# A change to a kernel

A Trainium2 kernel in raw Bass for eight cores. Each change is traced through the code before it is run; then its result is given, and at the end why.

## The inputs

From the reference program:

~~~python
kernel_name = 'mk_recurrent_d2_jaxref_1024_1cded3'
~~~

The reference program's inputs, by name, type and shape, before any split over the cores:

~~~text
L0_attn_x: float32 [8, 2048, 1024]
L0_attn_Wq: float32 [16, 64, 1024]
L0_attn_bq: float32 [16, 64]
L0_attn_Wk: float32 [16, 64, 1024]
L0_attn_bk: float32 [16, 64]
L0_attn_Wv: float32 [16, 64, 1024]
L0_attn_bv: float32 [16, 64]
L0_ffn_w_gate: float32 [2816, 1024]
L0_ffn_w_up: float32 [2816, 1024]
L0_ffn_w_down: float32 [1024, 2816]
L1_attn_norm_w: float32 [1024]
L1_attn_A_w: float32 [1024, 1024]
L1_attn_A_b: float32 [1024]
L1_attn_B_w: float32 [1024, 1024]
L1_attn_C_w: float32 [1024, 1024]
L1_attn_D_w: float32 [1024, 1024]
L1_attn_out_w: float32 [1024, 1024]
L1_attn_out_b: float32 [1024]
L1_ffn_norm_weight: float32 [1024]
L1_ffn_gate_w: float32 [8, 1024]
L1_ffn_w1: float32 [8, 2048, 1024]
L1_ffn_b1: float32 [8, 2048]
L1_ffn_w2: float32 [8, 1024, 2048]
L1_ffn_b2: float32 [8, 1024]
~~~

## The kernel

This version passes the check below. Parts that the changes do not touch are left out, as marked.

~~~python
# ... lines 1 to 3 stand in the diff
import concourse.mybir as mybir
from concourse.bass_types import AP
from concourse.bass_utils import run_bass_kernel_spmd
F32 = mybir.dt.float32
BF16 = mybir.dt.bfloat16
I32 = mybir.dt.int32
I16 = mybir.dt.int16
AF = mybir.ActivationFunctionType
ALU = mybir.AluOpType
AX = mybir.AxisListType
B, S, D = 8, 2048, 1024
NT = S // 128
ND = D // 128
H, HD = 16, 64
NP = H // 2
FFN_I = 2816
NI = FFN_I // 128
MOE_H = 2048
NE = 8
KB = 1024
SBUF_END = 229344
# ... lines 25 to 39 left out
class Prog:
    def __init__(self, which, eng, sems):
        null = _NullEng()
        self.which = which
# ... lines 44 to 53 left out
def run_block(nc, sems, narrative):
    with nc.Block() as block:
        @block.sync
        def _(e):
            narrative(Prog("sync", e, sems))
        @block.gpsimd
        def _(e):
            narrative(Prog("gpsimd", e, sems))
        @block.tensor
        def _(e):
            narrative(Prog("tensor", e, sems))
        @block.vector
        def _(e):
            narrative(Prog("vector", e, sems))
        @block.scalar
        def _(e):
            narrative(Prog("scalar", e, sems))
def alloc_sems(nc, names):
    return {n: nc.semaphore(n).__enter__() for n in names}
SEM_NAMES = ["sx0", "sx1", "sw0", "sw1", "sw2", "sw3", "gw0", "gw1", "gw2",
             "gw3", "gpd", "sac", "sb2", "ted", "ved", "sed", "std0", "std1",
# ... lines 75 to 81 stand in the diff
    def __init__(self, nc, pfx):
        self._nc = nc
        self._pfx = pfx
    def alloc_sbuf_tensor(self, name, shape, dtype, **kw):
        return self._nc.alloc_sbuf_tensor(self._pfx + name, shape, dtype, **kw)
# ... lines 87 to 96 left out
def strided_ap(t, offset, dims):
    b = t[:]
    return AP(b.tensor, b.offset + offset, [list(b.ap[0])] + [list(d) for d in dims])
def done_by(inst, ctr, n=1):
    inst.then_inc(ctr.h, n)
    return (ctr, ctr.bump(n))
def after(eng, *tokens):
    for t in tokens:
        if t is not None:
            eng.wait_ge(t[0].h, t[1])
def make_consts(nc):
    cur = [(nc.sbuf_base + 31) // 32 * 32]
    cs = {}
    def const(name, shape, dtype):
        size = 4 if dtype in (F32, I32) else 2
        for n in shape[1:]:
            size *= n
        cs[name] = nc.alloc_sbuf_tensor_at("k_" + name, shape, dtype, offset=cur[0])
        cur[0] += (size + 31) // 32 * 32
    W8 = NT * NE
    const("ident", [128, 128], BF16)
    const("identf", [128, 128], F32)
    const("negm", [128, 128], BF16)
# ... lines 120 to 126 stand in the diff
    const("nm0", [128, NT], F32)
    const("bst", [128, 4 * 12], F32)
    const("bs1", [128, 12], F32)
    const("rsum", [128, 8], F32)
    const("tri", [128, 128], BF16)
    const("ones", [128, 128], BF16)
    const("b1s", [128, 128], F32)
    const("abs", [128, ND], F32)
    const("nwa", [128, ND], F32)
# ... lines 136 to 152 left out
CAP = 640
NBLK = CAP // 128
SLOTS = NE * CAP
# ... lines 156 to 159 left out
def make_l1(nc, dram, pq, cs, big, pfx="e_"):
    x_h = dram["x1"]
# ... lines 162 to 168 left out
    ident, tri, ones, b1s, abs_ = (cs[n] for n in ("ident", "tri", "ones", "b1s", "abs"))
    nwa, nw2a, gwf, gws, rcs, zcol = (cs[n] for n in ("nwa", "nw2a", "gwf", "gws", "rcs",
                                                      "zcol"))
    mv, bst, rstd, c0, a1, c1, a2, c2, rq = (cs[n] for n in (
        "mv", "bs1", "rstd", "c0", "a1", "c1", "a2", "c2", "rq"))
    nn, sq, rr, lg, pw = (cs[n] for n in ("nn", "sq", "rr", "lg", "pw"))
# ... lines 175 to 177 left out
    def place(name, shape, dtype, off):
        return nc.alloc_sbuf_tensor_at(pfx + name, shape, dtype, offset=off)
# ... lines 180 to 199 left out
    def gate_set(tag, goff, woff):
        gs = {}
# ... lines 202 to 216 left out
    xt2 = [place(f"xt2{i}", [128, D], F32, zTa + i * 4 * KB) for i in range(4)]
# ... lines 218 to 230 left out
    def start(p, bank, fb_free, bufs, k_nw2, k_id, k_pw):
        V, A, T, G, Y = p.ve, p.se, p.te, p.gp, p.sy
        zb, zTt, tb, xr, nw2b = (bufs[n] for n in ("zb", "zTt", "tb", "xr", "nw2b"))
# ... lines 234 to 317 left out
        l1 = L1()
        l1.norm = norm
        l1.rest = lambda k_gu, k_dn, k_xst, k_fill: rest(
            p, k_gu, k_dn, k_xst, k_fill, k_con, k_tri, k_id, k_t, k_tst, k_zst, k_lg)
        return l1
    def rest(p, k_gu, k_dn, k_xst, k_fill, k_con, k_tri, k_id, k_t, k_tst, k_zst, k_lg):
        V, A, T, G, Y = p.ve, p.se, p.te, p.gp, p.sy
# ... lines 325 to 347 left out
        def load_piece():
# ... lines 349 to 365 left out
            piece_tok[k] = done_by(G.dma_start(out=d_, in_=s_), sem, 16)
# ... lines 367 to 370 left out
        def prep_abcd(nk, gs, extra=None):
# ... lines 372 to 405 left out
        k_m = done_by(V.tensor_tensor(msk[:], oh1[:], oh2[:], ALU.add), p.ved)
# ... lines 407 to 454 left out
        k_g = {n: {} for n in "abcd"}
        n_ch = [0]
        k_hT = {}
        carry = {}
        def abcd(nk, gs, meanwhile=None):
# ... lines 460 to 648 left out
        def gate_tile(tc, ks):
# ... lines 650 to 652 left out
            k = done_by(A.activation(g_, g_, AF.Identity, bias=c0[:, tc:tc + 1],
                                     scale=rstd[:, tc:tc + 1]), p.sed)
# ... lines 655 to 692 left out
        def load_x(tc):
            if tc < NT:
                after(Y, k_ab if tc == 0 else None, k_x2f.get(tc - 4))
                k_x2[tc] = done_by(Y.dma_start(
                    out=xt2[tc % 4][:], in_=x_h.ap()[tc * 128:(tc + 1) * 128, :]),
                    p.xts[tc % 4], 16)
        for tc in range(3):
            load_x(tc)
        for tc in range(NT):
# ... lines 702 to 704 left out
            k_n = done_by(A.activation(ot[r][:], xt2[r][:], AF.Identity,
                                       bias=c0[:, tc:tc + 1], scale=rstd[:, tc:tc + 1]),
# ... lines 707 to 722 left out
            k_m = done_by(V.tensor_tensor(ot[r][:], ot[r][:], gy[:, tc * D:(tc + 1) * D],
# ... lines 724 to 733 left out
MAGIC = 4194304.0
def make_l0(nc, dram, pq, psum, cs, big, new_l1, pfx="a_"):
    x_h = dram["x"]
    s0_h = dram["s0"]
    x1_h = dram["x1"]
    wg_h = dram["wg_img"]
    wd_h = dram["wd_img"]
# ... lines 741 to 747 stand in the diff
    xn_at = w_at + 48 * KB
    k_at = xn_at + 16 * KB
    q_at = k_at + 32 * KB
    v_at = q_at + 16 * KB
    zone = v_at + NP * NT * 130 * 2
    wT = place("wT", [128, ND * 3 * D], BF16, w_at)
    xnT = [place(f"xnT{i}", [128, ND * 512], BF16, xn_at + i * 8 * KB) for i in range(2)]
    kT = place("kT", [128, NP * S], BF16, k_at)
    qT = [place(f"qT{i}", [128, NP * 512], BF16, q_at + i * 8 * KB) for i in range(2)]
# ... lines 757 to 760 left out
    xt = place("xt", [128, D], F32, zone + 12 * KB)
# ... lines 762 to 764 left out
    xf = [place(f"xf{i}", [128, D], F32, zone + 4 * i * KB) for i in range(3)] + [xt]
    HW = FFN_I // 2
    qz = zone + 26 * KB
    qb = [place(f"qb{i}", [128, HW], F32, qz + i * HW * 4) for i in range(3)]
    cq = [place(f"cq{i}", [128, HW], BF16, qz + 3 * HW * 4 + i * HW * 2) for i in range(3)]
# ... lines 770 to 776 stand in the diff
    nw2b = place("nw2b", [128, D], F32, w_at + 140 * KB)
    sb = place("sb", [128, D], F32, zone)
    gb = place("gb", [128, D], F32, zone + 4 * KB)
    xr = place("xr", [128, D], F32, zone + 8 * KB)
    zTt = [place(f"zTt{i}", [128, D], BF16, zone + (12 + 2 * i) * KB) for i in range(2)]
    zb = place("zb", [128, D], BF16, zone + 16 * KB)
    tb = place("tb", [128, D], BF16, zone + 18 * KB)
    hqT = place("hqT", [128, FFN_I], BF16, zone + 20 * KB)
    def b3(ap, w):
        return AP(ap.tensor, ap.offset, [list(ap.ap[0]), list(ap.ap[1]), [0, w]])
    def narrative(p):
        V, A, T, G, Y = p.ve, p.se, p.te, p.gp, p.sy
# ... lines 789 to 816 stand in the diff
            V.bn_stats(s6[:, 6:12], buf[:, 512:1024])
            V.drain()
            V.bn_aggr(mv0[:, 2 * i:2 * i + 2], s6)
# ... lines 820 to 826 stand in the diff
            after(V, k)
            k_st[i] = done_by(V.scalar_tensor_tensor(
                nm0[:, i:i + 1], mv0[:, 2 * i:2 * i + 1], -1.0, rs0[:, i:i + 1],
                ALU.mult, ALU.mult), p.ved)
        fb = [0]
        fb_free = {}
        def bank():
            b = 6 + fb[0] % 2
            fb[0] += 1
            after(T, fb_free.get(b))
            return b
        k_xnT = {}
        k_q = {}
        k_k = {}
        k_v = {}
# ... lines 842 to 851 stand in the diff
                              p.sed)
        def turn_tile(i):
# ... lines 854 to 890 stand in the diff
                                xnT[c % 2][:, j * 512:(j + 1) * 512],
                                start=(j == 0), stop=(j == ND - 1))
# ... lines 893 to 900 stand in the diff
                fb_free[b] = k_q[c, hp] = done_by(A.activation(
                    dst[:, hp * 512:(hp + 1) * 512], pq[b], AF.Identity,
                    bias=bqs[:, hp:hp + 1], scale=0.125), p.sed)
            else:
                fb_free[b] = k_k[c, hp] = done_by(A.activation(
                    dst[:, hp * S + c * 512: hp * S + (c + 1) * 512], pq[b], AF.Identity,
                    bias=bks[:, hp:hp + 1], scale=1.0), p.sed)
            yield
# ... lines 909 to 915 stand in the diff
                                start=(j == 0), stop=(j == ND - 1))
                if j % 2 == 1 and j < ND - 1:
                    yield
            k = done_by(inst, p.ted)
            chunk_done[c] = k
            after(V, k, k_bv if (c, t4) == (0, 0) else None)
            src = AP(pq[b].tensor, pq[b].offset,
                     [list(pq[b].ap[0]), [128, 4], [64, 2], [1, 64]])
            bv = strided_ap(bvb, vh * 512, [[128, 4], [64, 2], [1, 64]])
            dst = strided_ap(vsb, vh * 4 * NT * 130 + tc * 130,
                             [[NT * 130, 4], [65, 2], [1, 64]])
# ... lines 927 to 938 stand in the diff
        def step():
            if cur[1] is None:
                if urgent:
                    cur[0], cur[1] = urgent.pop(0)
                elif tasks:
                    cur[0], cur[1] = tasks.pop(0)
                else:
                    return False
            if next(cur[1], "end") == "end":
                done.add(cur[0])
                cur[1] = None
                return step()
            return True
        def need(tags):
            while not all(t in done for t in tags):
                if not step():
                    assert all(t in done for t in tags), tags
        k_row = {}
        k_cfree = {}
        k_qfree = {}
        def quant_v(src_done, sl, w):
            q_, s_ = qb[sl][:, 0:w], sc[sl]
            nb = w // 16
            s_, r_ = s_[:, 0:nb], s_[:, nb:2 * nb]
            r3 = q_.rearrange("p (b w) -> p b w", w=16)
            after(V, src_done, k_qfree.get(sl))
            V.tensor_reduce(s_.rearrange("p (b o) -> p b o", o=1), r3,
                            axis=AX.X, op=ALU.max, apply_absolute_value=True)
            V.drain()
            yield
            V.tensor_scalar(s_, s_, 1.0 / 6.0, 1e-12, ALU.mult, ALU.max)
# ... lines 970 to 994 stand in the diff
            after(G, k)
# ... lines 996 to 1001 stand in the diff
                units.append((dram["wgu"].ap()[w * FFN_I + i * 128: w * FFN_I + (i + 1) * 128, :],
                              D, wg_h.ap()[:, (2 * i + w) * D:(2 * i + w + 1) * D]))
        for d in range(8):
            for c0, cw in ((0, 1024), (1024, 1024), (2048, 768)):
                units.append((dram["wd"].ap()[d * 128:(d + 1) * 128, c0:c0 + cw], cw,
                              wd_h.ap()[:, d * FFN_I + c0: d * FFN_I + c0 + cw]))
        k_img = {}
        def load_unit(u):
            if u < len(units):
                src, w, _ = units[u]
                after(Y, k_qfree.get(u % 3))
                k_row[u] = done_by(Y.dma_start(out=qb[u % 3][:, 0:w], in_=src),
                                   p.wls[u % 3], 16)
        k_wtr = {}
        def turn_unit(u, k):
            _, w, dst = units[u]
            b = bank()
            bk = pq[b].bitcast(BF16)
            after(T, k)
            for j in range(w // 128):
                inst = T.transpose(bk[:, j * 128:(j + 1) * 128],
                                   cq[u % 3][:, j * 128:(j + 1) * 128], ident[:])
                if j == 3:
                    yield
            k_cfree[u % 3] = done_by(inst, p.ted)
            o_ = wst[u % 2][:, 0:w]
            if u % 2:
                after(A, k_cfree[u % 3], k_img.get(u - 2))
                fb_free[b] = k = done_by(A.activation(o_, bk[:, 0:w], AF.Identity, scale=1.0),
                                         p.sed)
            else:
                after(V, k_cfree[u % 3], k_img.get(u - 2))
                fb_free[b] = k = done_by(V.tensor_copy(o_, bk[:, 0:w]), p.ved)
            after(Y, k)
            k_img[u] = done_by(Y.dma_start(out=dst, in_=o_), p.wss[u % 2], 16)
            yield
# ... lines 1038 to 1068 stand in the diff
                try:
                    next(g)
# ... lines 1071 to 1110 stand in the diff
        k_sf = {}
        k_so = {}
        n_so = [0]
        pend_s = []
        loops = [(qt, hp, kc) for qt in range(4) for hp in range(NP)
                 for kc in range(4 * qt + 4)]
        last_of_qt = {qt: max(i for i, l in enumerate(loops) if l[0] == qt)
                      for qt in range(4)}
        def s_half(qt, hp, hf, k):
            b = bank()
            after(T, k)
            for tt in range(2):
                for h in range(2):
                    o0 = (tt * 2 + h) * 65
# ... lines 1125 to 1151 left out
        def av(u):
            qt, hp, kc = loops[u]
            nkc = 4 * qt + 4
            off = max(0, kc - 4 * qt) * 128
            after(T, k_exp[u], k_ev.get("po") if kc == 0 else None)
            for h in range(2):
                o0 = hp * NT * 130 + kc * 130 + h * 65
# ... lines 1159 to 1162 left out
            if kc == nkc - 1:
# ... lines 1164 to 1166 left out
                k_ev["po"] = k = done_by(A.activation(sT[:], psum[0:65, 2048:3072],
                                                      AF.Identity, scale=1.0), p.sed)
                for hf in range(2):
                    urgent.append((("s", qt, hp, hf), s_half(qt, hp, hf, k)))
        k_wg = {}
        slices = [(0, 4), (4, 4), (8, 3), (11, 4), (15, 4), (19, 3)]
        img_next = [0]
# ... lines 1174 to 1187 stand in the diff
            off = max(0, kc - 4 * qt) * 128
            b = 2 * (u % 2)
            if kc == 0:
                tags = [("q", qt, hp)]
                for c in range(qt + 1):
                    tags.append(("k", c, hp))
                    tags += [("v", c, hp // 4, t4) for t4 in range(4)]
                need(tags)
# ... lines 1196 to 1204 left out
            if diag:
                for h in range(2):
                    inst = T.matmul(pq[b + h][:, off:off + 128], ident[:], negm[:],
                                    start=False, stop=True)
            k_qk[u] = qk_last[qt] = done_by(inst, p.ted)
            if kc == nkc - 1:
                qk_hp[qt, hp] = k_qk[u]
            after(A, k_qk[u], k_av.get(u - 3))
            pb = pq[b]
            k_exp[u] = done_by(A.activation(
# ... lines 1215 to 1231 stand in the diff
                while img_next[0] < 4 and ("w", 2 * sum(slices[img_next[0]]) - 1) in done:
                    load_slice(img_next[0], chunk_done[3])
                    img_next[0] += 1
                if img_next[0] == 4 and hp >= 3 and ("w", 2 * sum(slices[4]) - 1) in done:
                    load_slice(4, qk_hp[3, 2])
                    img_next[0] = 5
                if img_next[0] == 5 and hp >= 6 and ("w", 2 * sum(slices[5]) - 1) in done:
                    load_slice(5, qk_hp[3, 5])
                    img_next[0] = 6
        av(len(loops) - 1)
        quant_steps(10 ** 6 - 1)
# ... lines 1243 to 1246 left out
        k_attn = k_av[len(loops) - 1]
        n_u = len(units)
        after(Y, k_attn, qk_last[3], k_img[n_u - 1], k_img[n_u - 2])
        k_wd = done_by(Y.dma_start(out=wd[:], in_=wd_h.ap()), p.wdl, 16)
        k_s0 = [k_so[n_so[0] - 1], k_so[n_so[0] - 2]]
        k_nw2 = done_by(Y.dma_start(out=nw2b[:],
# ... lines 1253 to 1260 stand in the diff
        k_hq = {}
        k_hT = {}
        k_dn = {}
        k_gu = {}
        k_x1l = {}
        k_sl = {}
        k_x1 = {}
        k_x1f = {}
        k_sg = {}
# ... lines 1270 to 1291 stand in the diff
            after(T, k_xq[t])
            for j in range(ND):
# ... lines 1294 to 1300 stand in the diff
            i0, n = slices[s]
            w = n * 128
            b = 2 * (s % 2)
            hf = s // 3
            after(T, k_xqT[t], k_wg[s] if t == 0 else None)
            for half in range(2):
                after(T, k_h.get((half, s % 2)))
                for j in range(ND):
                    inst = T.matmul(pq[b + half][:, 0:w], xqT[t % 2][:, j * 128:(j + 1) * 128],
                                    strided_ap(wg, (2 * i0 + half) * D + j * 128,
                                               [[2 * D, n], [1, 128]]),
                                    start=(j == 0), stop=(j == ND - 1))
                k = done_by(inst, p.ted)
                if half == 0:
                    after(A, k, k_qfree.get(hf) if s % 3 == 0 else None)
                    o0 = (i0 - 11 * hf) * 128
                    d_ = qb[hf][:, o0:o0 + w]
                    k_h[0, s % 2] = k_s = done_by(A.activation(d_, pq[b][:, 0:w], AF.Silu),
                                                  p.sed)
            k_gu[t] = k
# ... lines 1321 to 1344 stand in the diff
            k_sl[t] = done_by(Y.dma_start(out=sb[:], in_=s0_h.ap()[t * 128:(t + 1) * 128, :]),
                              p.sls, 16)
            after(Y, k_x1f.get(t - 2), k_xst.get(t - 2))
# ... lines 1348 to 1426 stand in the diff
    p.ve.bn_stats(stt[:, 0:6], xtile[:, 0:512])
    p.ve.bn_stats(stt[:, 6:12], xtile[:, 512:1024])
# ... lines 1429 to 1445 left out
    inst = p.se.activation(xn_out, xtile, AF.Identity,
                           bias=stt[:, 12:13], scale=stt[:, 15:16])
    if out2 is not None:
        inst = p.se.activation(out2, xtile, AF.Identity,
                               bias=stt[:, 12:13], scale=stt[:, 15:16])
    return inst
def make_l1_attn(nc, dram, pq, pfx="c_"):
    x_h = dram["x1"]
# ... lines 1454 to 1462 left out
    xt = [nc.alloc_sbuf_tensor(f"xt{i}", [128, D], F32) for i in range(2)]
# ... lines 1464 to 1476 left out
    ident = nc.alloc_sbuf_tensor("ident_s", [128, 128], BF16)
    stats = nc.alloc_sbuf_tensor("stats", [128, 32], F32)
# ... lines 1479 to 1485 left out
    def narrative(p):
        p.gp.dma_start(out=ident[:], in_=id_h.ap()).then_inc(p.gpd.h, 16)
# ... lines 1488 to 1505 left out
        for (dst, row) in ((nwb, nwr), (obb, obr)):
            for vh in range(2):
# ... lines 1508 to 1515 left out
                p.se.activation(dst[:, vh * 512:(vh + 1) * 512], bank[:],
                                AF.Identity, scale=1.0).then_inc(p.sed.h, 1)
# ... lines 1518 to 1526 left out
        for i in range(NT):
# ... lines 1528 to 1538 left out
            _emit_layernorm(p, xn1t[sl][:], xt[sl][:], stt).then_inc(p.sed.h, 1)
# ... lines 1540 to 1566 left out
            p.se.activation(xn2b[sl][:], tmp[:], AF.Identity,
                            scale=stt[:, 2:3]).then_inc(p.sed.h, 1)
# ... lines 1569 to 1594 left out
        for nk in range(ND):
# ... lines 1596 to 1608 left out
            for w in range(4):
                for ch in range(4):
# ... lines 1611 to 1628 left out
                    elif w == 1:
                        p.se.activation(gb_[:, ch * 512:(ch + 1) * 512], bank[:],
                                        AF.Identity, scale=1.0).then_inc(p.sed.h, 1)
# ... lines 1632 to 1703 left out
def make_l1_ffn(nc, dram, pq, pfx="d_"):
    x_h = dram["x1"]
# ... lines 1706 to 1717 left out
    xt = [nc.alloc_sbuf_tensor(f"xt{i}", [128, D], F32) for i in range(2)]
    tmp = nc.alloc_sbuf_tensor("tmp", [128, D], F32)
    tb = [nc.alloc_sbuf_tensor(f"tb{i}", [128, D], BF16) for i in range(2)]
# ... lines 1721 to 1726 left out
    b1s = nc.alloc_sbuf_tensor("b1s", [128, 128], F32)
# ... lines 1728 to 1732 left out
    ident = nc.alloc_sbuf_tensor("ident_s", [128, 128], BF16)
    stats = nc.alloc_sbuf_tensor("stats", [128, 32], F32)
# ... lines 1735 to 1742 left out
    def narrative(p):
        p.gp.dma_start(out=ident[:], in_=id_h.ap()).then_inc(p.gpd.h, 16)
# ... lines 1745 to 1762 left out
        for vh in range(2):
# ... lines 1764 to 1769 left out
            p.se.activation(nwb[:, vh * 512:(vh + 1) * 512], bank[:],
                            AF.Identity, scale=1.0).then_inc(p.sed.h, 1)
# ... lines 1772 to 1777 left out
        for i in range(NT):
# ... lines 1779 to 1811 left out
            p.se.activation(tb[sl][:], tmp[:], AF.Identity,
                            scale=stt[:, 2:3]).then_inc(p.sed.h, 1)
# ... lines 1814 to 1833 left out
        for tc in range(NT):
# ... lines 1835 to 1846 left out
            p.se.activation(gl[:, tc * NE:(tc + 1) * NE], bank[:, 0:NE],
                            AF.Identity, scale=1.0).then_inc(p.sed.h, 1)
# ... lines 1849 to 1888 left out
        for e in range(NE):
# ... lines 1890 to 1917 left out
            for vh in range(2):
# ... lines 1919 to 1923 left out
                p.se.activation(b2b[:, vh * 512:(vh + 1) * 512], bank[:],
                                AF.Identity, scale=1.0).then_inc(p.sed.h, 1)
# ... lines 1926 to 2057 left out
    dram = {}
    for n, sh in _EXT_INPUTS:
        dram[n] = nc.dram_tensor(n, sh, F32, kind="ExternalInput")
    for n, sh in _INTERNALS:
        dram[n] = nc.dram_tensor(n, sh, F32, kind="Internal")
    for n, sh in _INTERNALS_BF:
        dram[n] = nc.dram_tensor(n, sh, BF16, kind="Internal")
    dram["out"] = nc.dram_tensor("out", [S, D], F32, kind="ExternalOutput")
    psum = nc.alloc_psum_tensor("psum", [128, 4096], F32)
    pq = [psum[:, 512 * i:512 * (i + 1)] for i in range(8)]
# ... lines 2068 to 2073 left out
    cs, big = make_consts(nc)
# ... lines 2075 to 2077 left out
        l1, k_gu, k_dn, k_xst, k_fill = layer0(p)
# ... lines 2079 to 2094 left out
    bk = np.asarray(inputs["L0_attn_bk"], dtype=np.float32).reshape(H * HD)
# ... lines 2096 to 2160 left out
~~~

## The check

Each version is built for the chip and then run in the instruction-level simulator with its race detector on. The run must end, and the outputs must be finite and agree with the reference within bounds. A version can fail by a data race, a semaphore race, a deadlock, NaN or inf, wrong values, a read of memory that it has not written, or a refusal by the build. The simulator fills memory that was never written with NaN and refuses most reads of bytes that still belong to an earlier tile. The race detector takes semaphore waits and drains, with what follows from them, as order. Queue order serves between TensorE's matmuls and transposes, except in the row-tile case below; on another engine it does not order a compute instruction's write after an earlier compute instruction's read, whatever the distance. It also counts as data races, when nothing orders them, two engines on one PSUM bank and 32-partition quadrant, reads included; two matmuls from different row tiles of one tiling mode into one bank and quadrant; and two Pool instructions in which different Q7 cores both read or both write the same 16 partitions, the cores being counted from each operand's start partition. A wait on an engine's compute instruction covers its earlier compute instructions. Most reads of SBUF or PSUM bytes last written under another tensor's name are refused, padding included.

## Change 1, to the kernel above

~~~diff
--- before.py
+++ after.py
@@ -1,3 +1,4 @@
+import itertools
 import numpy as np
 import ml_dtypes
 import concourse.bass as bass
@@ -75,7 +76,7 @@
              "stx0", "stx1", "pod", "scs", "zfs", "lxc", "bvs", "xls", "sls",
              "wdl", "tls", "zls", "zst", "tst", "tris", "obrs", "ows"]
 SEM_GROUPS = {"rings": 8, "wfs": 3, "xts": 8, "xrs": 3, "b2s": 2, "oss": 2, "gas": 4,
-              "fin": 4, "wqs": 6, "lxs": 5, "lxg": 4, "wls": 3, "wss": 2, "sos": 2, "wgs": 6,
+              "fin": 4, "wqs": 10, "lxs": 5, "lxg": 4, "wls": 3, "wss": 2, "sos": 2, "wgs": 6,
               "x1l": 2, "x1w": 2}
 SEM_NAMES += [f"{g}{i}" for g, n in SEM_GROUPS.items() for i in range(n)]
 class _NSWrap:
@@ -120,7 +121,6 @@
     const("bqs", [128, ND], F32)
     const("bks", [128, ND], F32)
     const("mv0", [128, 2 * NT], F32)
-    const("ckb", [128, 1], F32)
     const("ve0", [128, NT], F32)
     const("pw", [128, 4], F32)
     const("rs0", [128, NT], F32)
@@ -741,7 +741,7 @@
     def place(name, shape, dtype, off):
         return nc.alloc_sbuf_tensor_at(pfx + name, shape, dtype, offset=off)
     ident, identf, negm = cs["ident"], cs["identf"], cs["negm"]
-    ckb, ve0, pw = cs["ckb"], cs["ve0"], cs["pw"]
+    ve0, pw = cs["ve0"], cs["pw"]
     bqs, bks = cs["bqs"], cs["bks"]
     mv0, rs0, nm0, bst, rsum = cs["mv0"], cs["rs0"], cs["nm0"], cs["bst"], cs["rsum"]
     w_at = big
@@ -770,7 +770,9 @@
     sz = qz + 18 * HW
     sc = [place(f"sc{i}", [128, 2 * (HW // 16)], F32, sz + i * 704) for i in range(3)]
     xqT = [place(f"xqT{i}", [128, D], BF16, sz + 3 * 704 + i * 2 * KB) for i in range(2)]
-    assert sz + 3 * 704 + 4 * KB <= SBUF_END, sz + 3 * 704 + 4 * KB
+    xt2 = place("xt2", [128, D], F32, sz + 3 * 704)
+    zt = place("zt", [128, 512], BF16, sz + 3 * 704 + 4 * KB)
+    assert sz + 3 * 704 + 5 * KB <= SBUF_END, sz + 3 * 704 + 5 * KB
     wg = place("wg", [128, 2 * NI * D], BF16, w_at)
     wd = place("wd", [128, 8 * FFN_I], BF16, w_at + 88 * KB)
     x1t = [place(f"x1t{i}", [128, D], F32, w_at + (132 + 4 * i) * KB) for i in range(2)]
@@ -789,28 +791,40 @@
         for t, h in ((ident, "ident"), (negm, "negm")):
             k_id = done_by(G.dma_start(out=t[:], in_=dram[h].ap()), p.gpd, 16)
         k_w = {}
-        for i, (n, col) in enumerate((("q0", 0), ("k0", D), ("v0", 2 * D), ("q1", 512),
-                                      ("k1", D + 512), ("v1", 2 * D + 512))):
-            k_w[n] = done_by(G.dma_start(
-                out=wT[:].rearrange("p (j c) -> p j c", j=ND)[:, :, col:col + 512],
+        pieces = [("q", 0, 0, 256), ("k", 0, D, 256), ("v", 0, 2 * D, 512),
+                  ("q", 1, 256, 256), ("k", 1, D + 256, 256),
+                  ("q", 2, 512, 256), ("k", 2, D + 512, 256), ("v", 1, 2 * D + 512, 512),
+                  ("q", 3, 768, 256), ("k", 3, D + 768, 256)]
+        for i, (n, g, col, w) in enumerate(pieces):
+            k_w[n, g] = done_by(G.dma_start(
+                out=wT[:].rearrange("p (j c) -> p j c", j=ND)[:, :, col:col + w],
                 in_=dram["wqkvT"].ap().rearrange("(j p) c -> p j c", p=128)
-                [:, :, col:col + 512]), p.wqs[i], 16)
-            if n == "v0":
+                [:, :, col:col + w]), p.wqs[i], 16)
+            if (n, g) == ("v", 0):
                 k_bv = done_by(G.dma_start(
                     out=bvb[:], in_=dram["bv_row"].ap().partition_broadcast(128)),
                     p.bvs, 16)
         k_ld = {}
+        k_xf = {}
+        def x_buf(i):
+            return i if i < 4 else 3 + (i + 1) % 2
+        def load_x(i):
+            n = x_buf(i)
+            if i >= 5:
+                after(Y, k_xf[i - 2])
+            k_ld[i] = done_by(Y.dma_start(out=(xf + [xt2])[n][:],
+                                          in_=x_h.ap()[i * 128:(i + 1) * 128, :]), p.lxs[n], 16)
         for i in range(4):
-            k_ld[i] = done_by(Y.dma_start(out=xf[i][:], in_=x_h.ap()[i * 128:(i + 1) * 128, :]),
-                              p.lxs[i], 16)
+            load_x(i)
         for t, h in ((bqs, "bq_act"), (bks, "bk_act"), (identf, "ident")):
             k_con = done_by(Y.dma_start(out=t[:], in_=dram[h].ap()), p.lxc, 16)
+        load_x(4)
         k_one = done_by(V.memset(strided_ap(vsb, 64, [[65, 2 * NP * NT], [1, 1]]), 1.0), p.ved)
         V.memset(pw[:, 0:3], -0.5)
-        V.memset(pw[:, 3:4], 0.5)
-        k_ckb = done_by(V.memset(ckb[:], 1.2 * MAGIC), p.ved)
+        k_pw = done_by(V.memset(pw[:, 3:4], 0.5), p.ved)
         k_st = {}
-        def bn(i, buf):
+        def bn(i):
+            buf = (xf + [xt2])[x_buf(i)]
             after(V, k_ld[i])
             s6 = bst[:, (i % 4) * 12:(i % 4) * 12 + 12]
             V.bn_stats(s6[:, 0:6], buf[:, 0:512])
@@ -820,7 +834,7 @@
             V.drain()
             k = done_by(V.tensor_scalar(ve0[:, i:i + 1], mv0[:, 2 * i + 1:2 * i + 2], 1e-5,
                                         None, ALU.add), p.ved)
-            after(G, k, k_ckb)
+            after(G, k, k_pw)
             k = done_by(G.tensor_tensor(rs0[:, i:i + 1], ve0[:, i:i + 1], pw[:, 0:1],
                                         ALU.pow), p.pod)
             yield
@@ -842,10 +856,10 @@
         k_qk = {}
         qk_last = {}
         k_tr = {}
-        k_xf = {}
         chunk_done = {}
         done = set()
-        def norm_tile(i, buf):
+        def norm_tile(i):
+            buf = (xf + [xt2])[x_buf(i)]
             after(A, k_ld[i], k_st[i], k_tr.get(i - 2))
             k_xf[i] = done_by(A.activation(xnb[i % 2][:], buf[:], AF.Identity,
                                            bias=nm0[:, i:i + 1], scale=rs0[:, i:i + 1]),
@@ -854,37 +868,24 @@
             c = i // 4
             b = bank()
             bk = pq[b].bitcast(BF16)
+            assert c < 2 or all(tag in done for tag, _ in chunk_tasks(c - 2))
             after(T, k_xf[i], k_id if i == 0 else None)
             for j in range(ND):
                 inst = T.transpose(bk[:, j * 128:(j + 1) * 128],
                                    xnb[i % 2][:, j * 128:(j + 1) * 128], ident[:])
+                if j == 3:
+                    yield
             k_tr[i] = done_by(inst, p.ted)
             after(V, k_tr[i], chunk_done.get(c - 2))
             fb_free[b] = k_xnT[c] = done_by(V.tensor_copy(
                 strided_ap(xnT[c % 2], (i % 4) * 128, [[512, ND], [1, 128]]),
                 bk.rearrange("p (j c) -> p j c", j=ND)), p.ved)
-        def load_xt(i):
-            after(Y, k_xf[i - 1])
-            k_ld[i] = done_by(Y.dma_start(out=xt[:], in_=x_h.ap()[i * 128:(i + 1) * 128, :]),
-                              p.lxs[4], 16)
-        def norm_chunk(c):
-            for i in range(4 * c, 4 * c + 4):
-                load_xt(i)
-                yield
-                g = bn(i, xt)
-                next(g)
-                yield
-                yield
-                next(g, None)
-                norm_tile(i, xt)
-                yield
-                yield
-                turn_tile(i)
-                yield
+            yield
         def qk_group(which, c, hp):
             b = bank()
+            assert c == 0 or all(("x", i) in done for i in range(4 * c, 4 * c + 4))
             base, dst = (0, qT[c % 2]) if which == "q" else (D, kT)
-            after(T, k_w[which + str(hp // 4)], k_xnT[c])
+            after(T, k_w[which, hp // 2], k_xnT[c])
             for j in range(ND):
                 inst = T.matmul(pq[b], wT[:, j * 3 * D + base + hp * 128:
                                           j * 3 * D + base + hp * 128 + 128],
@@ -893,8 +894,7 @@
                 if j % 2 == 1 and j < ND - 1:
                     yield
             k = done_by(inst, p.ted)
-            if hp == NP - 1:
-                chunk_done[c] = k
+            chunk_done[c] = k
             after(A, k, k_con)
             if which == "q":
                 after(A, qk_last.get(c - 2))
@@ -909,7 +909,8 @@
         def v_group(c, vh, t4):
             tc = 4 * c + t4
             b = bank()
-            after(T, k_w["v" + str(vh)], k_xnT[c])
+            assert c == 0 or all(("x", i) in done for i in range(4 * c, 4 * c + 4))
+            after(T, k_w["v", vh], k_xnT[c])
             for j in range(ND):
                 inst = T.matmul(pq[b], xnT[c % 2][:, j * 512 + t4 * 128: j * 512 + t4 * 128 + 128],
                                 wT[:, j * 3 * D + 2 * D + vh * 512: j * 3 * D + 2 * D + vh * 512 + 512],
@@ -927,12 +928,14 @@
             fb_free[b] = k_v[c, vh] = done_by(V.tensor_tensor(dst, src, bv, ALU.add), p.ved)
             yield
         def chunk_tasks(c):
-            for half in range(2):
-                for w in "qk":
-                    for hp in range(4 * half, 4 * half + 4):
+            def qk(*hps):
+                for hp in hps:
+                    for w in "qk":
                         yield (w, c, hp), qk_group(w, c, hp)
+            def v(vh):
                 for t4 in range(4):
-                    yield ("v", c, half, t4), v_group(c, half, t4)
+                    yield ("v", c, vh, t4), v_group(c, vh, t4)
+            return itertools.chain(qk(0), v(0), qk(1, 2, 3), v(1), qk(4, 5, 6, 7))
         urgent = []
         tasks = []
         cur = [None, None]
@@ -970,25 +973,17 @@
             V.drain()
             V.reciprocal(r_, s_)
             V.drain()
-            yield
             return done_by(V.tensor_tensor(r3, r3, b3(r_, 16), ALU.mult), p.ved)
-        def quant_c(k, sl, w, on_scalar):
-            q_, c_ = qb[sl][:, 0:w], cq[sl][:, 0:w]
-            if on_scalar:
-                after(A, k, k_cfree.get(sl))
-                k = done_by(A.activation(c_, q_, AF.Square, scale=831.9), p.sed)
-                after(A, k)
-                return done_by(A.activation(c_, c_, AF.Identity, bias=ckb[:], scale=1.0), p.sed)
-            after(V, k, k_cfree.get(sl))
-            hi = q_.bitcast(I16)
-            hi = AP(hi.tensor, hi.offset + 1, [list(hi.ap[0]), [2, w]])
-            V.tensor_scalar(c_.bitcast(I16), hi, 0x7F80, None, ALU.bitwise_and)
-            V.drain()
-            return done_by(V.tensor_scalar(c_, c_, 1.0, 1.5 * MAGIC, ALU.max, ALU.mult), p.ved)
+        def quant_c(k, sl, w):
+            after(A, k, k_cfree.get(sl))
+            return done_by(A.activation(cq[sl][:, 0:w], qb[sl][:, 0:w], AF.Abs, scale=MAGIC),
+                           p.sed)
         def quant_g(k, sl, w):
             q_, c_, s_ = qb[sl][:, 0:w], cq[sl][:, 0:w], sc[sl][:, 0:w // 16]
             r3 = q_.rearrange("p (b w) -> p b w", w=16)
             after(V, k)
+            V.tensor_scalar(c_, c_, 1.5 * MAGIC, None, ALU.max)
+            V.drain()
             k = done_by(V.tensor_tensor(q_, q_, c_, ALU.add), p.ved)
             after(G, k)
             k = done_by(G.tensor_tensor(q_, q_, c_, ALU.subtract), p.pod)
@@ -996,6 +991,17 @@
             k_qfree[sl] = k = done_by(G.tensor_tensor(
                 c_.rearrange("p (b w) -> p b w", w=16), r3, b3(s_, 16), ALU.mult), p.pod)
             return k
+        k_xq = {}
+        def x_load(t):
+            if t < NT:
+                after(Y, k_qfree.get(2))
+                k_ld[t] = done_by(Y.dma_start(out=qb[2][:, 0:D],
+                                              in_=x_h.ap()[t * 128:(t + 1) * 128, :]),
+                                  p.xls, 16)
+        def x_norm(t):
+            after(A, k_ld[t])
+            k_xf[t] = done_by(A.activation(qb[2][:, 0:D], qb[2][:, 0:D], AF.Identity,
+                                           bias=nm0[:, t:t + 1], scale=rs0[:, t:t + 1]), p.sed)
         units = []
         for i in range(NI):
             for w in range(2):
@@ -1038,31 +1044,42 @@
         def quant_units():
             load_unit(0)
             load_unit(1)
-            k_c = {}
             k_m = {}
             for u in range(len(units) + 1):
-                g = iter(())
                 if u < len(units):
                     w = units[u][1]
                     g = quant_v(k_row[u], u % 3, w)
                     next(g)
-                    yield
-                    next(g)
-                if u >= 1:
-                    k_m[u - 1] = quant_g(k_c[u - 1], (u - 1) % 3, units[u - 1][1])
-                load_unit(u + 2)
-                if u >= 2:
-                    urgent.append((("w", u - 2), turn_unit(u - 2, k_m[u - 2])))
                 yield
                 if u < len(units):
                     k = finish(g)
-                    yield
+                yield
+                load_unit(u + 2)
+                yield
+                if u >= 1:
+                    urgent.append((("w", u - 1), turn_unit(u - 1, k_m[u - 1])))
+                if u < len(units):
                     if u >= 3:
                         need([("w", u - 3)])
-                    k_c[u] = quant_c(k, u % 3, w, on_scalar=(u % 3 != 0))
-                    yield
-            u = len(units) - 1
-            urgent.append((("w", u), turn_unit(u, k_m[u])))
+                    k = quant_c(k, u % 3, w)
+                yield
+                if u < len(units):
+                    k_m[u] = quant_g(k, u % 3, w)
+                yield
+            x_load(0)
+            yield
+            yield
+            x_norm(0)
+            yield
+            g = quant_v(k_xf[0], 2, D)
+            next(g)
+            yield
+            k = finish(g)
+            yield
+            k = quant_c(k, 2, D)
+            yield
+            k_xq[0] = quant_g(k, 2, D)
+            x_load(1)
             yield
         def finish(g):
             while True:
@@ -1071,40 +1088,51 @@
                 except StopIteration as e:
                     return e.value
         quant = quant_units()
-        q_total = len(units) * 4 + 2
+        q_total = len(units) * 5 + 13
         q_done = [0]
         def quant_steps(n):
             while q_done[0] < n:
                 q_done[0] += 1
                 if next(quant, "end") == "end":
                     q_done[0] = 10 ** 6
-        gs = [bn(i, xf[i]) for i in range(4)]
-        for i in range(4):
-            next(gs[i])
+        gs = [bn(i) for i in range(4)]
+        for i in range(5):
+            if i < 4:
+                next(gs[i])
             if i:
                 next(gs[i - 1], None)
-                norm_tile(i - 1, xf[i - 1])
-                turn_tile(i - 1)
-        next(gs[3], None)
-        norm_tile(3, xf[3])
-        turn_tile(3)
+                norm_tile(i - 1)
+                for _ in turn_tile(i - 1):
+                    pass
         after(T, k_con)
-        first = list(chunk_tasks(0))
-        for n, (tag, t) in enumerate(first[:12]):
-            tasks.append((tag, t))
-            need([tag])
-            quant_steps(n)
-        tasks.extend(first[12:])
-        for c in range(1, 4):
-            tasks.append((("n", c), norm_chunk(c)))
+        load_x(5)
+        for c in range(4):
             tasks.extend(chunk_tasks(c))
-        k_zero = done_by(G.memset(xqT[0][:], 0.0), p.pod)
-        after(Y, k_zero)
-        z_ = xqT[0][:]
-        k_fill = done_by(Y.dma_start(
-            out=dram["xs"].ap().rearrange("(p r) d -> p r d", p=128),
-            in_=AP(z_.tensor, z_.offset, [list(z_.ap[0]), [0, SLOTS // 128], [1, D]])),
-            p.zfs, 16)
+        need([t[0] for t in tasks[:6]])
+        aux = {}
+        gn = {}
+        def x_event(u, what, i):
+            aux.setdefault(u, []).append((what, i))
+        for c, u0, gap, a1_, a2_ in ((1, 1, 5, 2, 4), (2, 36, 8, 3, 6), (3, 100, 10, 4, 8)):
+            for n in range(4):
+                i, u = 4 * c + n, u0 + gap * n
+                if i > 5:
+                    x_event(u - gap - gap // 2 + 4, "load", i)
+                x_event(u, "stats", i)
+                x_event(u + a1_, "norm", i)
+                x_event(u + a2_, "turn", i)
+        def aux_steps(u):
+            for what, i in aux.get(u, ()):
+                if what == "load":
+                    load_x(i)
+                elif what == "stats":
+                    gn[i] = bn(i)
+                    next(gn[i])
+                elif what == "norm":
+                    next(gn[i], None)
+                    norm_tile(i)
+                else:
+                    urgent.append((("x", i), turn_tile(i)))
         k_exp = {}
         k_av = {}
         k_ev = {}
@@ -1174,14 +1202,19 @@
         def load_slice(s, k_room):
             i0, n = slices[s]
             us = [u for u in range(2 * i0, 2 * (i0 + n))]
-            after(Y, k_room, k_img[us[-1]], k_img[us[-2]])
-            k_wg[s] = done_by(Y.dma_start(
+            after(A, k_room, k_img[us[-1]], k_img[us[-2]])
+            k_wg[s] = done_by(A.dma_start(
                 out=wg[:, 2 * i0 * D: 2 * (i0 + n) * D],
                 in_=wg_h.ap()[:, 2 * i0 * D: 2 * (i0 + n) * D]), p.wgs[s], 16)
         qk_hp = {}
-        q0_ = 12
+        rate = (3.0, 1.5, 1.0, 1.0)
+        cost = []
+        for qt, hp, kc in loops:
+            w = (512 - max(0, kc - 4 * qt) * 128) / 512
+            cost.append(max(0.2 + 0.86 * w + 0.45 * rate[qt] * (hp < 5 or qt < 3),
+                            0.2 + 0.82 * w + 0.12 * rate[qt] + 0.35))
+        total = sum(cost) * 0.95
         spent = 0.0
-        total = sum(512 - max(0, kc - 4 * qt) * 128 for qt, hp, kc in loops)
         credit = 0.0
         for u, (qt, hp, kc) in enumerate(loops):
             nkc = 4 * qt + 4
@@ -1215,17 +1248,14 @@
                 strided_ap(es[u % 3], off, [[512, 2], [1, 512 - off]]),
                 AP(pb.tensor, pb.offset + off, [list(pb.ap[0]), [512, 2], [1, 512 - off]]),
                 AF.Exp), p.sed)
-            left = last_of_qt[qt] - u + 1
-            open_ = sum(1 for t in tasks if t[0][1] <= qt + 1) * 4
-            credit += open_ / left if qt < 3 else 0.0
+            aux_steps(u)
+            credit += rate[qt]
             n = int(credit)
             credit -= n
-            for _ in range(max(n, 1)):
+            for _ in range(n + min(2, 2 * len(urgent))):
                 step()
-            if urgent:
-                step()
-            spent += 512 - off
-            quant_steps(int(q0_ + (q_total - q0_) * min(1.0, spent / (total * 0.97))))
+            spent += cost[u]
+            quant_steps(int(q_total * min(1.0, spent / total)))
             if u >= 1:
                 av(u - 1)
             if qt == 3 and ("v", 3, 1, 3) in done:
@@ -1253,8 +1283,7 @@
                                     in_=dram["normw2_row"].ap().partition_broadcast(128)),
                         p.lxc, 16)
         k_zone = k_s0 + [k_img[n_u - 1], k_img[n_u - 2], k_ev["po"], k_sf[0]]
-        l1 = new_l1(p, bank, fb_free, dict(zb=zb, zTt=zTt, tb=tb, xr=xr, nw2b=nw2b), k_nw2, k_id, k_ckb)
-        k_xq = {}
+        l1 = new_l1(p, bank, fb_free, dict(zb=zb, zTt=zTt, tb=tb, xr=xr, nw2b=nw2b), k_nw2, k_id, k_pw)
         k_xqT = {}
         k_g = {}
         k_h = {}
@@ -1270,22 +1299,6 @@
         k_gs = {}
         k_xst = {}
         k_sbf = {}
-        def drive(g):
-            try:
-                next(g)
-            except StopIteration as e:
-                return e.value
-            return None
-        def x_load(t):
-            if t < NT:
-                after(Y, k_qfree.get(2))
-                k_ld[t] = done_by(Y.dma_start(out=qb[2][:, 0:D],
-                                              in_=x_h.ap()[t * 128:(t + 1) * 128, :]),
-                                  p.xls, 16)
-        def x_norm(t):
-            after(A, k_ld[t])
-            k_xf[t] = done_by(A.activation(qb[2][:, 0:D], qb[2][:, 0:D], AF.Identity,
-                                           bias=nm0[:, t:t + 1], scale=rs0[:, t:t + 1]), p.sed)
         def x_turn(t):
             b = bank()
             bk = pq[b].bitcast(BF16)
@@ -1294,7 +1307,7 @@
                 inst = T.transpose(bk[:, j * 128:(j + 1) * 128],
                                    cq[2][:, j * 128:(j + 1) * 128], ident[:])
             k_cfree[2] = done_by(inst, p.ted)
-            after(A, k_cfree[2], k_gu.get(t - 2), k_fill if t == 0 else None)
+            after(A, k_cfree[2], k_gu.get(t - 2))
             fb_free[b] = k_xqT[t] = done_by(A.activation(xqT[t % 2][:], bk, AF.Identity,
                                                          scale=1.0), p.sed)
         def gate_up(t, s):
@@ -1321,24 +1334,23 @@
             after(V, k, k_s)
             k_h[1, s % 2] = k_g[hf] = done_by(V.tensor_tensor(d_, pq[b + 1][:, 0:w], d_,
                                                               ALU.mult), p.ved)
-        def h_turn(t, part):
-            b = bank()
-            bk = pq[b].bitcast(BF16)
-            c0, n = ((0, 8), (8, 3), (11, 8), (19, 3))[part]
-            hf = part // 2
-            if t == 0 and part == 0:
+        def h_turn(t, hf):
+            after(T, k_hq[t, hf])
+            if t == 0 and hf == 0:
                 after(A, *k_zone)
-            after(T, k_hq[t, hf])
-            for c in range(n):
-                o0 = (c0 + c - 11 * hf) * 128
-                inst = T.transpose(bk[:, c * 128:(c + 1) * 128], cq[hf][:, o0:o0 + 128],
-                                   ident[:])
-            k_cfree[hf] = k = done_by(inst, p.ted)
-            after(A, k, k_dn.get(t - 1))
-            fb_free[b] = k_hT[t] = done_by(A.activation(
-                hqT[:, c0 * 128:(c0 + n) * 128], bk[:, 0:n * 128], AF.Identity, scale=1.0),
-                p.sed)
-        def down_loads(t):
+            for c0, n in ((11 * hf, 8), (11 * hf + 8, 3)):
+                b = bank()
+                bk = pq[b].bitcast(BF16)
+                for c in range(n):
+                    o0 = (c0 + c - 11 * hf) * 128
+                    inst = T.transpose(bk[:, c * 128:(c + 1) * 128], cq[hf][:, o0:o0 + 128],
+                                       ident[:])
+                k_cfree[hf] = k = done_by(inst, p.ted)
+                after(A, k, k_dn.get(t - 1))
+                fb_free[b] = k_hT[t] = done_by(A.activation(
+                    hqT[:, c0 * 128:(c0 + n) * 128], bk[:, 0:n * 128], AF.Identity, scale=1.0),
+                    p.sed)
+        def tail_loads(t):
             after(Y, k_sbf.get(t - 1))
             if t == 0:
                 after(Y, *k_zone)
@@ -1348,79 +1360,98 @@
             k_x1l[t] = done_by(Y.dma_start(out=x1t[t % 2][:],
                                            in_=x_h.ap()[t * 128:(t + 1) * 128, :]),
                                p.x1l[t % 2], 16)
-        def down(t):
+        def down(t, half):
             after(T, k_hT[t], k_wd if t == 0 else None, k_gs.get(t - 1))
-            for half in range(2):
-                for c in range(NI):
-                    inst = T.matmul(pq[4 + half], hqT[:, c * 128:(c + 1) * 128],
-                                    strided_ap(wd, half * 4 * FFN_I + c * 128,
-                                               [[FFN_I, 4], [1, 128]]),
-                                    start=(c == 0), stop=(c == NI - 1))
+            for c in range(NI):
+                inst = T.matmul(pq[4 + half], hqT[:, c * 128:(c + 1) * 128],
+                                strided_ap(wd, half * 4 * FFN_I + c * 128,
+                                           [[FFN_I, 4], [1, 128]]),
+                                start=(c == 0), stop=(c == NI - 1))
             k_dn[t] = done_by(inst, p.ted)
-            after(A, k_dn[t], k_sg.get(t - 1))
-            k_gs[t] = done_by(A.activation(gb[:], psum[:, 2048:3072], AF.Silu), p.sed)
+        def residual(t):
             after(V, k_gs[t], k_sl[t])
             k_sbf[t] = k = done_by(V.tensor_tensor(gb[:], gb[:], sb[:], ALU.mult), p.ved)
             after(G, k, k_x1l[t])
             k_sg[t] = k_x1[t] = done_by(G.tensor_tensor(x1t[t % 2][:], x1t[t % 2][:], gb[:],
                                                         ALU.add), p.pod)
+        def x1_store(t):
             after(Y, k_x1[t])
             k_xst[t] = done_by(Y.dma_start(out=x1_h.ap()[t * 128:(t + 1) * 128, :],
                                            in_=x1t[t % 2][:]), p.x1w[t % 2], 16)
-        x_load(0)
-        x_norm(0)
-        k_xq[0] = quant_g(quant_c(finish(quant_v(k_xf[0], 2, D)), 2, D, False), 2, D)
-        x_load(1)
+        k_zero = done_by(G.memset(zt[:], 0.0), p.pod)
+        ZP = 8
+        zr = SLOTS // 128 // ZP
+        def zero_piece(i):
+            if not 0 <= i < ZP:
+                return None
+            after(Y, k_zero)
+            z_ = zt[:]
+            return done_by(Y.dma_start(
+                out=dram["xs"].ap().rearrange("(p r) d -> p r d", p=128)
+                [:, i * zr:(i + 1) * zr, :],
+                in_=AP(z_.tensor, z_.offset, [list(z_.ap[0]), [0, 2 * zr], [1, 512]])),
+                p.zfs, 16)
         x_turn(0)
+        k_c = {}
+        k_fill = None
         for t in range(NT + 2):
             live, prev, more = t < NT, 0 <= t - 1 < NT, t + 1 < NT
-            nrm = iter(())
-            if 0 <= t - 2 < NT:
-                nrm = l1.norm(t - 2, x1t[t % 2], k_x1, k_x1f)
+            done_ = 0 <= t - 2 < NT
+            nrm = l1.norm(t - 2, x1t[t % 2], k_x1, k_x1f) if done_ else iter(())
+            if done_:
+                after(A, k_dn[t - 2], k_sg.get(t - 3))
+                k_gs[t - 2] = done_by(A.activation(gb[:], psum[:, 2048:3072], AF.Silu), p.sed)
             if more:
                 x_norm(t + 1)
+            if prev:
+                k_hq[t - 1, 1] = quant_g(k_c[1], 1, HW)
+            if done_:
+                residual(t - 2)
+            if prev:
+                tail_loads(t - 1)
+            if done_:
+                x1_store(t - 2)
             if live:
                 gate_up(t, 0)
             if prev:
                 h_turn(t - 1, 0)
+            if more:
+                k = finish(quant_v(k_xf[t + 1], 2, D))
+            if live:
+                gate_up(t, 1)
+            if more:
+                k = quant_c(k, 2, D)
+            if live:
+                gate_up(t, 2)
+            if prev:
                 h_turn(t - 1, 1)
             if more:
-                qx = quant_v(k_xf[t + 1], 2, D)
-                next(qx)
-            if live:
-                gate_up(t, 1)
-            next(nrm, None)
-            if more:
-                kc = quant_c(finish(qx), 2, D, True)
-            if live:
-                gate_up(t, 2)
-            if more:
-                k_xq[t + 1] = quant_g(kc, 2, D)
+                k_xq[t + 1] = quant_g(k, 2, D)
                 x_load(t + 2)
+            k_fill = zero_piece(t - 2) or k_fill
             next(nrm, None)
             if live:
-                q0 = quant_v(k_g[0], 0, HW)
-                next(q0)
                 gate_up(t, 3)
-                kc0 = quant_c(finish(q0), 0, HW, True)
+            if live:
+                k = finish(quant_v(k_g[0], 0, HW))
                 gate_up(t, 4)
-                k_hq[t, 0] = quant_g(kc0, 0, HW)
-            if prev:
-                down_loads(t - 1)
+                k = quant_c(k, 0, HW)
             next(nrm, None)
             if live:
+                k_hq[t, 0] = quant_g(k, 0, HW)
                 gate_up(t, 5)
             if more:
                 x_turn(t + 1)
+            next(nrm, None)
             if prev:
-                h_turn(t - 1, 2)
-                h_turn(t - 1, 3)
+                down(t - 1, 0)
             if live:
-                k_hq[t, 1] = quant_g(quant_c(finish(quant_v(k_g[1], 1, HW)), 1, HW, True), 1, HW)
+                k = finish(quant_v(k_g[1], 1, HW))
+            next(nrm, None)
             if prev:
-                down(t - 1)
-            for _ in nrm:
-                pass
+                down(t - 1, 1)
+            if live:
+                k_c[1] = quant_c(k, 1, HW)
         return l1, k_gu[NT - 1], k_dn[NT - 1], k_xst, k_fill
     return narrative
 def _emit_layernorm(p, xn_out, xtile, stt, eps=1e-5, out2=None):
~~~

### Trace

1. Hunks in order.
   - `wqs` grows to 10. `ckb` is removed.
   - `xt2` (4 KB) is placed over `xqT[0..1]`, with `zt` (1 KB) above it.
   - Weights load in ten pieces. x tiles load through `x_buf`/`load_x`. `bn`, `norm_tile` and `turn_tile` become tile events.
   - `chunk_done[c]` is set by every q/k group. `chunk_tasks` is reordered.
   - `quant_c` uses `AF.Abs`, and `quant_g` gains the max. The `quant_units` schedule changes, with tile 0 quantised inside it.
   - The start-up loop and the `aux` events are new. `load_slice` moves to the A queue.
   - Pacing by `cost` is new. The FFN loop is reordered, and the xs zero fill goes out in 8 pieces.

2. Space. The distance from `w_at` to the end of `zt` is 112 KB (114688) + 33280 + 26624 + 25344 + 2112 + 5120 = 207168 bytes. The limit 229344 leaves 22176 bytes for `big`. The constants are partly left out, so the total cannot be formed.

3. Weight pieces. Ten pieces use `p.wqs[0..9]`, one semaphore each. `k_w[which, hp // 2]` gives groups 0 to 3, each 256 columns wide, which is two head pairs. The keys ("v",0) and ("v",1) exist. Closed by `k_w[n, g]`.

4. x buffers. Tile 4 takes buffer 4, tile 5 takes 3, tile 6 takes 4, and so on to tile 15 in 3. `load_x(6)` waits `k_xf[4]`. It is traced at u = 11-5-2+4 = 8, and norm 4 is traced at u = 3. `load_x(15)` is traced at u = 119 and waits `k_xf[13]`, traced at 114. Norm i waits for its stats, so the V read is covered as well. Each `lxs[n]` has one load in flight.

5. Does `xqT[0]` overwrite `xt2` while it is being read? `x_turn(0)` on A waits `k_cfree[2]`. Those transposes follow `k_xq[0]`, which follows A's `quant_c`, traced long after norm 14 (u = 124). The wait chain covers A's earlier read. No race here.

6. Rounding. For |q| in [2,4), |q|·2^22 lies in [2^23,2^24), where the fp32 spacing is 1. For [4,6] the spacing is 2, and below 2 it is 0.5 with the floor 1.5·2^22. A bf16 value that rounds up to the binade edge still gives the edge value. Numerically this matches the former masks. V waits for A's token before its in-place max, and the drain separates it from the add. `abs` is an every-set filler function by the Trainium skill's page "ScalarE: Activation LUTs".

7. Quant slots. At iteration u, `load_unit(u + 2)` waits `k_qfree` of unit u-1, set at the end of the previous iteration. `quant_c(u)` comes after `need([("w", u - 3)])`, so `k_cfree` is the right token. Nothing is open there.

8. Pacing and the new asserts. A q/k or v group takes 4 steps, so a chunk takes 96. Six groups of chunk 0 are done first, leaving 72. At rate 3 chunk 1 starts near u = 24, and ("x",7) is queued at u = 20. At rate 1.5 chunk 2 starts near u = 80, against tile 11 at u = 66. Chunk 3 starts near u = 168, against tile 15 at u = 138. Extra steps are granted only while `urgent` holds items, and those items use most of them. The yields of `s_half` are left out, so the exact numbers are not fixed, but the margins are positive.

9. `xnT` reuse. `turn_tile` asserts that chunk c-2 is complete and V waits `chunk_done.get(c - 2)`, which is then the last group's token. Chunk 0 must be finished at u = 28 by `need`, before the turn at u = 42. Closed.

10. Is the `load_slice` guard still sound under the new task order? The guard is `if qt == 3 and ("v", 3, 1, 3) in done:`, with `load_slice(img_next[0], chunk_done[3])`. Formerly each half issued q, k, then v, so ("v",3,1,3) was the very last task of chunk 3. Now the order is `qk(0), v(0), qk(1, 2, 3), v(1), qk(4, 5, 6, 7)`. ("v",3,1,3) ends at step 64 of 96, and eight q/k groups remain.

11. Numbers. At u = 192 about 24 steps of chunk 3 are done, and the 64th falls near u = 232. The queue may run ahead. For all 96 to be done already at u = 192 it would have to be 72 steps ahead, yet about 30 steps ahead at u = 138 would trip the assert on ("x",15). So groups of hp 4 to 7 remain when the guard first holds. The other condition, ("w", 7), was met long before.

12. What is overwritten? `wg` starts at `w_at`, as `wT` does. Slice 0 writes `wg[:, 0:8192]`, which is bytes 0 to 16383 of each partition. `wT` rows are 6 KB per j, so j = 0, 1 and most of j = 2 are hit. `qk_group("q", 3, 4..7)` and the k groups read `wT[:, j * 3 * D + base + hp * 128 ...]` for all j. Slices 1 to 3 extend the writes to 60 KB, over the rest of `wT` and into `xnT`, whose chunk 3 half (`xnT[1]`, 56 to 64 KB) is also still being read.

13. Does any wait close this? `k_room` is `chunk_done[3]`, now only the latest group traced so far, so later groups are not included. Those later T groups wait for `k_w[which, hp // 2]`, `k_xnT[3]` and a bank token. None of them is `k_wg[s]`. The DMA is issued on the A queue, and a later A instruction proves nothing about its landing. The DMA write and the matmul reads are unordered.

14. Remaining places. The zero pieces run at t = 2 to 9: 8 pieces of 5 rows cover the 40, and the last token of `zfs` is 128, the full count. Source `[128,10,512]` and destination `[128,5,1024]` hold the same number of elements; the Trainium skill does not say whether differing shapes are refused. Whether later code writes `zt`'s bytes before waiting for `k_fill` is left out. In the FFN loop A's Silu reads banks 4 and 5 after `k_dn[t - 2]`, and `down` waits `k_gs.get(t - 1)`. That order holds.

15. Weighing. The `wg` load against chunk 3's remaining q/k projections is met on every schedule, since the traced program itself lacks the wait. Forecast: an unordered DMA write and TensorE read of the same SBUF bytes, reported as a data race. A refusal because the bytes carry the name `wg`, or wrong keys and queries, would be the later face of the same fault.

Verdict before the run: it fails with a data race (chance of passing: 5 in 100).

### Result

The version failed with a data race.

~~~text
RaceCondition: Single-core race (core 0)
WRITE(a_wg_192) without proper synchronization with prior op READ(a_wT_157) which is PE instruction #2599, but this WRITE is only synchronized with PE instructions through #2598. The current op is SDMA packets on HWDGE queue of Activation (qActDynamicHW) engines 0,1,2,3,4,5,6,7,8,9,10,11,12,13,14,15 (#0 on engine 0).
Prior Instruction I-6640 :  PE Matmult out=[dt.float32@psum_set+3072:[[4096, 128], [1, 512]]] in=[dt.bfloat16@a_xnT1_159_set:[[4096, 128], [1, 512]], dt.bfloat16@a_wT_157_set+512:[[24576, 128], [1, 128]]] start_tensor_calc=True stop_tensor_calc=False tile_size=(128, 128) tile_position=(0, 0) 
Current Instruction I-35906 : ACT DMACopy out=[dt.bfloat16@a_wg_192_set:[[45056, 128], [1, 8192]]] in=[dt.bfloat16@wg_img_set:[[45056, 128], [1, 8192]]] queue=qActDynamicHW mode=Copy oob_is_err=True cce_op=AluOpType.bypass single_packet=False ant_dge_precooked=True  update:S[wgs0]+=16
~~~

## Trying a fix

Steps 10 to 13 found it. `a_wg_192` is slice 0's load; PE #2599 is the first matmul of ("q", 3, 4), by `a_wT_157_set+512` and `a_xnT1`; the wait covers #2598. The guard must name chunk 3's last task, ("k", 3, 7), keeping the new order.

~~~diff
--- before.py
+++ after.py
@@ -1259,5 +1259,5 @@
             if u >= 1:
                 av(u - 1)
-            if qt == 3 and ("v", 3, 1, 3) in done:
+            if qt == 3 and ("k", 3, NP - 1) in done:
                 while img_next[0] < 4 and ("w", 2 * sum(slices[img_next[0]]) - 1) in done:
                     load_slice(img_next[0], chunk_done[3])
~~~

Once ("k", 3, 7) is done, `chunk_done[3]` is its token and covers every earlier TensorE read of `wT` and `xnT`. Slice 4, which reaches into `xnT[1]`, follows on the same A queue after that wait. `need` forces the task by u = 304, so the slices still load in the loop. The main risk is a second fault in the reordered FFN loop: the yields of `norm` and later uses of `zt`'s bytes are left out. Chance of passing: 77 in 100.

The patched version passed the check.

The pass confirms the guard as the fault and shows no second one in the FFN loop, on the simulator; the patched version was not run on a chip. The patch cures the fault: the loads now follow chunk 3's last projection. It gives up the overlap of slices 0 to 3 with the last eight groups, which was the unsafe part. That all slices load inside the loop rests on quant pacing and was not shown separately.

## Why change 1 failed

The rule that decides the case comes from the message and the Trainium skill's architecture page: engines are ordered only by semaphores, so a DMA may overwrite weights only after a wait that counts their last reader. In the starting kernel `("v", 3, 1, 3)` was chunk 3's last task, so the same guard was sound. A chip could be harmed too: slice 0's load waits for none of the weight reads of the hp 4 to 7 groups (not run).

The trace in hindsight. The forecast before the run was right, by the right cause; steps 10 to 13 decided it. Step 11 leaned on pacing whose `s_half` yields are left out, and its bound at u = 138 does not by itself limit gains up to u = 192; the message settles that groups remained. The patched version carries the same `zt` fill and `x_buf` loads, so the build accepts step 14's differing shapes and the detector raises nothing on steps 5, 7 and 9; none of this shows chip behaviour.

To carry over. When a change reorders a task list, check each guard that uses one task's tag to mean that all are done, and check that the "last" token it passes on was taken after the final reader of the buffer about to be overwritten.
